# A change to a kernel

A Trainium2 kernel in Tile. Each change is traced through the code before it is run; then its result is given, and at the end why.

## The kernel

This version passes the check below.

~~~python
from contextlib import ExitStack
from itertools import chain
import concourse.bass as bass
import concourse.tile as tile
from concourse import mybir
from concourse.masks import make_identity
from concourse._compat import with_exitstack
F32 = mybir.dt.float32
BF16 = mybir.dt.bfloat16
F16 = mybir.dt.float16
F32R = mybir.dt.float32r
AF = mybir.ActivationFunctionType
ALU = mybir.AluOpType
AX = mybir.AxisListType
LN_EPS = 1e-5
ATT_EPS = 1e-6
MIN_SCALE = 1e-12
BLK = 16
ONE = 2.0**-14
TO_512 = 2.0**32
SHORT = 1.0 - 2.0**-13
STEP = 2.0**12
DOWN = 1.0 - 3 * 2.0**-24
@with_exitstack
def kernel_body(
    ctx: ExitStack,
    tc: tile.TileContext,
    x: bass.AP,
    wq: bass.AP,
    bq: bass.AP,
    wk: bass.AP,
    bk: bass.AP,
    wv: bass.AP,
    bv: bass.AP,
    gamma: bass.AP,
    w_gate: bass.AP,
    w_up: bass.AP,
    w_down: bass.AP,
    out: bass.AP,
):
    nc = tc.nc
    B, C, L = x.shape
    FF = w_gate.shape[0]
    P = 128
    T = 2
    GT = T * P
    NG = C // GT
    N = B * NG
    KC = L // P
    NB = FF // 64
    HF = T * FF
    NIC = HF // P
    CB = P // BLK
    NS = NIC + T * L // P
    I32 = mybir.dt.int32
    U16 = mybir.dt.uint16
    ctx.enter_context(tc.manual_schedule())
    const = ctx.enter_context(tc.tile_pool(name="const", bufs=1))
    small = ctx.enter_context(tc.tile_pool(name="small", bufs=3))
    tok = ctx.enter_context(tc.tile_pool(name="tok", bufs=1))
    alg = ctx.enter_context(tc.tile_pool(name="alg", bufs=1))
    ps_tp = ctx.enter_context(tc.tile_pool(name="ps_tp", bufs=2, space=bass.MemoryType.PSUM))
    ps_gu = ctx.enter_context(tc.tile_pool(name="ps_gu", bufs=3, space=bass.MemoryType.PSUM))
    ps_od = ctx.enter_context(tc.tile_pool(name="ps_od", bufs=1, space=bass.MemoryType.PSUM))
    dram = ctx.enter_context(tc.tile_pool(name="dram", bufs=2, space=bass.MemoryType.DRAM))
    ps_at = ctx.enter_context(tc.tile_pool(name="ps_at", bufs=1, space=bass.MemoryType.PSUM))
    ps_gr = ctx.enter_context(tc.tile_pool(name="ps_gr", bufs=1, space=bass.MemoryType.PSUM))
    def group_of(t: bass.AP, n: int) -> bass.AP:
        b, g = divmod(n, NG)
        return t[b, g * GT : (g + 1) * GT, :].rearrange("(p t) d -> p t d", t=T)
    x_sb = {}
    def load_x(n: int):
        if n < N:
            xt = tok.tile([P, T, L], F32, tag="x", name=f"x_{n}", bufs=5)
            nc.sync.dma_start(xt, group_of(x, n))
            x_sb[n] = xt
    x_last = {}
    def reload_x(n: int, tag: str = "xl"):
        if 0 <= n < N:
            x_last[n] = tok.tile([P, T, L], F32, tag=tag, name=f"xl_{n}", bufs=2)
            nc.sync.dma_start(x_last[n], group_of(x, n))
    chunks = [(j0, min(4, NB - j0)) for j0 in range(0, NB, 4)]
    wgu_n = []
    load_x(0)
    for j0, nb in chunks:
        tag, bufs = ("h", 3) if len(wgu_n) < 2 else ("hqt", 1)
        w = tok.tile([P, HF], F32, tag=tag, name=f"wgu_n{j0}", bufs=bufs)
        rows = slice(j0 * 64, (j0 + nb) * 64)
        for p0, part, queue in ((0, w_gate, nc.sync if j0 else nc.scalar), (64, w_up, nc.sync)):
            queue.dma_start(
                w[p0 : p0 + 64, 0 : nb * L].rearrange("p (j k) -> p j k", k=L),
                part[rows, :].rearrange("(j p) k -> p j k", p=64),
            )
        wgu_n.append(w)
        load_x(len(wgu_n))
    wqk_n = const.tile([P, 2, KC, L], F32, tag="wqk_n", name="wqk_n")
    nc.sync.dma_start(wqk_n[:, 0], wq.rearrange("(t p) k -> p t k", p=P))
    nc.sync.dma_start(wqk_n[:, 1], wk.rearrange("(t p) k -> p t k", p=P))
    wv_sb = const.tile([P, KC, L + 2], F32, tag="wv", name="wv_sb")
    for i in range(2):
        o = i * (P + 1)
        nc.sync.dma_start(
            wv_sb[:, :, o : o + P], wv[:, i * P : (i + 1) * P].rearrange("(t p) k -> p t k", p=P)
        )
    bqk_col = const.tile([P, 2 * KC], F32, tag="bqk", name="bqk_col")
    nc.sync.dma_start(bqk_col[:, 0:KC], bq.rearrange("(c p) -> p c", p=P))
    nc.sync.dma_start(bqk_col[:, KC:], bk.rearrange("(c p) -> p c", p=P))
    nc.sync.dma_start(wv_sb[:, :, P], bv.rearrange("(c p) -> p c", p=P))
    gam = const.tile([P, 1], F32, tag="gam", name="gam")
    nc.sync.dma_start(gam, gamma.partition_broadcast(P))
    load_x(4)
    wd_n = tok.tile([P, NS * P], F32, tag="se", name="wd_n", bufs=2)[:, 0:HF]
    nc.sync.dma_start(
        wd_n.rearrange("p (t i) -> p t i", t=KC), w_down.rearrange("(t p) i -> p t i", p=P)
    )
    load_x(5)
    load_x(6)
    ident = const.tile([P, P], F32, tag="ident", name="ident")
    make_identity(nc, ident)
    ident16 = const.tile([P, P], BF16, tag="ident16", name="ident16")
    nc.scalar.copy(ident16, ident)
    nc.gpsimd.memset(wv_sb[:, :, L + 1 : L + 2], 1.0)
    xns = []
    for i in range(4):
        xn = const.tile([P, T, L + 1], F32, tag=f"xn{i}", name=f"xn{i}")
        nc.gpsimd.memset(xn[:, :, L : L + 1], 1.0)
        xns.append(xn)
    nc.scalar.activation(small.tile([P, 1], F32, tag="warm", name="warm"), ident[:, 0:1], AF.Silu)
    def largest(sc: bass.AP, src: bass.AP):
        nc.vector.tensor_reduce(
            sc, src.rearrange("p a (n k) -> p a n k", k=BLK), AX.X, ALU.max, apply_absolute_value=True
        )
    def inverse(sc: bass.AP, nm: str, turned=None) -> bass.AP:
        n = sc.shape[1]
        tag = "invw" if turned is None else "inv"
        inv = small.tile([P, NS * CB], F32, tag=tag, name=f"inv_{nm}", bufs=2)[:, 0:n]
        nc.vector.tensor_scalar(sc, sc, 1.0 / 6.0, MIN_SCALE, ALU.mult, ALU.max)
        if turned is None:
            nc.vector.reciprocal(inv, sc)
        else:
            nc.vector.reciprocal(inv.rearrange("p (g b) -> p g b", b=CB), turned)
        return inv
    def over(y: bass.AP, src: bass.AP, inv: bass.AP):
        a, n = src.shape[1], inv.shape[1]
        nc.vector.scalar_tensor_tensor(
            y.rearrange("p (a n k) -> p a n k", a=a, k=BLK),
            src.rearrange("p a (n k) -> p a n k", k=BLK),
            DOWN,
            inv.rearrange("p (a n) -> p a n", a=a).unsqueeze(3).to_broadcast([P, a, n // a, BLK]),
            ALU.mult,
            ALU.mult,
        )
    def scaled(src: bass.AP, y: bass.AP, nm: str, multiplier=nc.vector):
        a = src.shape[1]
        n = y.shape[1] // BLK
        sc = small.tile([P, NIC * CB], F32, tag="sch", name=f"sc_{nm}")[:, 0:n]
        largest(sc, src)
        inv = inverse(sc, nm)
        if multiplier is nc.vector:
            over(y, src, inv)
        else:
            nc.vector.tensor_scalar(inv, inv, DOWN, None, ALU.mult)
            multiplier.tensor_tensor(
                y.rearrange("p (a n k) -> p a n k", a=a, k=BLK),
                src.rearrange("p a (n k) -> p a n k", k=BLK),
                inv.rearrange("p (a n) -> p a n", a=a).unsqueeze(3).to_broadcast([P, a, n // a, BLK]),
                ALU.mult,
            )
        return sc, y, nm
    def short(y: bass.AP, nm: str):
        return short_part(grid_tile(y, nm), y, 0, y.shape[1])
    def grid_tile(y: bass.AP, nm: str):
        if nm[0] in "gd":
            t = tok.tile([P, NS * P], F32, tag="y", name=f"t_{nm}", bufs=1).bitcast(F16)
        else:
            t = tok.tile([P, NS * P], F16, tag="t", name=f"t_{nm}", bufs=2)
        return t[:, 0 : y.shape[1]]
    def short_part(t: bass.AP, y: bass.AP, lo: int, hi: int):
        upper = y.bitcast(BF16).rearrange("p (f two) -> p f two", two=2)[:, :, 1]
        nc.scalar.activation(t[:, lo:hi], upper[:, lo:hi], AF.Copy, scale=ONE * (1.0 + 2.0**-8))
        return t
    def on_grid(t: bass.AP, nm: str):
        q = t.bitcast(U16)
        nc.vector.tensor_scalar(q, q, TO_512, -TO_512, ALU.add, ALU.add)
        return t
    def rounded(state, t) -> bass.AP:
        sc, y, nm = state
        q = on_grid(t, nm)
        nc.vector.tensor_tensor(
            y.rearrange("p (n k) -> p n k", k=BLK),
            q.rearrange("p (n k) -> p n k", k=BLK),
            sc.unsqueeze(2).to_broadcast([P, sc.shape[1], BLK]),
            ALU.mult,
        )
        return y
    def inv_sqrt_first(v: bass.AP, nm: str):
        shape = list(v.shape)
        y = small.tile(shape, F32, tag=f"isq_y{shape}", name=f"isq_y_{nm}")
        r = small.tile(shape, F32, tag=f"isq_r{shape}", name=f"isq_r_{nm}")
        nc.vector.tensor_scalar(y.bitcast(I32), v.bitcast(I32), 1, None, ALU.logical_shift_right)
        nc.vector.tensor_scalar(
            y.bitcast(I32), y.bitcast(I32), -1.0, float(0x5F3759DF), ALU.mult, ALU.add
        )
        return y, r
    def inv_sqrt_steps(dst: bass.AP, v: bass.AP, y: bass.AP, r: bass.AP):
        for i in range(3):
            nc.gpsimd.tensor_tensor(r, y, y, ALU.mult)
            nc.gpsimd.tensor_tensor(r, r, v, ALU.mult)
            nc.gpsimd.tensor_scalar(r, r, -0.5, 1.5, ALU.mult, ALU.add)
            nc.gpsimd.tensor_tensor(y if i < 2 else dst, y, r, ALU.mult)
    def inv_sqrt(dst: bass.AP, v: bass.AP, nm: str):
        y, r = inv_sqrt_first(v, nm)
        for i in range(3):
            nc.vector.tensor_tensor(r, y, y, ALU.mult)
            nc.vector.scalar_tensor_tensor(r, r, -0.5, v, ALU.mult, ALU.mult)
            nc.vector.scalar_tensor_tensor(y if i < 2 else dst, r, 1.5, y, ALU.add, ALU.mult)
    stats, xnt, xqt, hs, gates = {}, {}, {}, {}, {}
    grams, whole, ready = {}, {}, {}
    def statistics(*ns: int):
        ns = [n for n in ns if n < N]
        if not ns:
            return
        K = T * len(ns)
        mv = small.tile([P, 3 * T, 2], F32, tag="mv", name=f"mv_{ns[0]}")[:, 0:K, :]
        st = small.tile([P, 3 * T, 6], F32, tag="bn", name=f"bn_{ns[0]}", bufs=2)[:, 0:K, :]
        for i, n in enumerate(ns):
            for t in range(T):
                nc.vector.bn_stats(st[:, i * T + t, :], x_sb[n][:, t, :])
        for i in range(K):
            nc.vector.bn_aggr(mv[:, i, :], st[:, i, :])
        ve = small.tile([P, 3 * T], F32, tag="ve", name=f"ve_{ns[0]}", bufs=2)[:, 0:K]
        nc.vector.tensor_scalar(ve, mv[:, :, 1], LN_EPS, None, ALU.add)
        return ns, mv, ve, inv_sqrt_first(ve, f"ln{ns[0]}")
    pair = {}
    def sums_of(n: int):
        if n >= N:
            return
        if n % 2:
            pair["ns"] = []
            for tag in ("total", "minus", "square"):
                pair[tag] = small.tile([P, 2 * T], F32, tag=tag, name=f"{tag}_{n}", bufs=2)
        i = len(pair["ns"]) * T
        pair["ns"].append(n)
        total, minus, square = (pair[tag][:, i : i + T] for tag in ("total", "minus", "square"))
        xn = xns[n % len(xns)]
        for t in range(T):
            nc.scalar.activation(xn[:, t, 0:L], x_sb[n][:, t, :], AF.Copy, accum_out=total[:, t : t + 1])
            yield
        nc.scalar.activation(minus, total, AF.Copy, scale=-1.0 / L)
        for t in range(T):
            nc.scalar.activation(
                xn[:, t, 0:L],
                x_sb[n][:, t, :],
                AF.Square,
                bias=minus[:, t : t + 1],
                accum_out=square[:, t : t + 1],
            )
            yield
    def deviation_steps():
        ns = pair["ns"]
        K = T * len(ns)
        minus, square = pair["minus"][:, 0:K], pair["square"][:, 0:K]
        v, y, r, rstd, shift = (
            small.tile([P, 2 * T], F32, tag=f"{tag}p", name=f"{tag}p_{ns[0]}")[:, 0:K]
            for tag in ("ve", "isq_y", "isq_r", "rstd", "shift")
        )
        nc.vector.tensor_scalar(v, square, 1.0 / L, LN_EPS, ALU.mult, ALU.add)
        yield
        nc.vector.tensor_scalar(y.bitcast(I32), v.bitcast(I32), 1, None, ALU.logical_shift_right)
        yield
        nc.vector.tensor_scalar(
            y.bitcast(I32), y.bitcast(I32), -1.0, float(0x5F3759DF), ALU.mult, ALU.add
        )
        yield
        for i in range(3):
            nc.vector.tensor_tensor(r, y, y, ALU.mult)
            yield
            nc.vector.scalar_tensor_tensor(r, r, -0.5, v, ALU.mult, ALU.mult)
            yield
            nc.vector.scalar_tensor_tensor(y if i < 2 else rstd, r, 1.5, y, ALU.add, ALU.mult)
            yield
        nc.vector.tensor_tensor(shift, minus, rstd, ALU.mult)
        for i, n in enumerate(ns):
            part = slice(i * T, (i + 1) * T)
            stats[n] = rstd[:, part], shift[:, part]
    def deviations(state):
        if state is None:
            return
        ns, mv, ve, first = state
        K = T * len(ns)
        rstd = small.tile([P, 3 * T], F32, tag="rstd", name=f"rstd_{ns[0]}")[:, 0:K]
        shift = small.tile([P, 3 * T], F32, tag="shift", name=f"shift_{ns[0]}")[:, 0:K]
        nc.gpsimd.tensor_scalar(shift, mv[:, :, 0], -1.0, None, ALU.mult)
        inv_sqrt_steps(rstd, ve, *first)
        nc.gpsimd.tensor_tensor(shift, shift, rstd, ALU.mult)
        for i, n in enumerate(ns):
            part = slice(i * T, (i + 1) * T)
            stats[n] = rstd[:, part], shift[:, part]
    def normalize(n: int):
        if n >= N:
            return
        rstd, shift = stats.pop(n)
        for t in range(T):
            nc.scalar.activation(
                xns[n % len(xns)][:, t, 0:L],
                x_sb[n][:, t, :],
                AF.Identity,
                scale=rstd[:, t : t + 1],
                bias=shift[:, t : t + 1],
            )
    def evict(dst: bass.AP, src: bass.AP):
        nc.scalar.copy(dst, src)
    def evict_over_one(dst: bass.AP, src: bass.AP):
        nc.scalar.activation(dst, src, AF.Copy, scale=1.0 / ONE)
    def gram_step(n: int):
        if n >= N:
            return
        b, g = divmod(n, NG)
        if g == 0:
            grams[b] = ps_gr.tile([P, 512], F32, tag="gram", name=f"gram_{b}")
        xn = xns[n % len(xns)]
        for t in range(T):
            for c, o in ((0, 0), (1, L + 1)):
                nc.tensor.matmul(
                    grams[b][:, o : o + L + 1 - c * P],
                    xn[:, t, c * P : (c + 1) * P],
                    xn[:, t, c * P : L + 1],
                    start=(g == 0 and t == 0 and c == 0),
                    stop=(g == NG - 1 and t == T - 1),
                    skip_group_check=True,
                )
    def turn_xn(n: int):
        if n >= N:
            return
        xn = xns[n % len(xns)]
        tp = ps_tp.tile([P, 512], F32, tag="tp", name=f"tp_xn{n}")
        for c in range(KC):
            for t in range(T):
                o = c * GT + t * P
                nc.tensor.transpose(tp[:, o : o + P], xn[:, t, c * P : (c + 1) * P], ident)
        xt = tok.tile([P, KC, GT], F32, tag="xnt", name=f"xnt_{n}", bufs=10)
        evict(xt.rearrange("p c t -> p (c t)"), tp)
        xnt[n] = xt
    def tokens(n: int) -> bass.AP:
        return xns[n % len(xns)][:, :, 0:L]
    def scale_x(n: int):
        y = tok.tile([P, T * L], F32, tag="f", name=f"y_x{n}", bufs=2)
        return scaled(tokens(n), y, f"x{n}")
    SPLIT = 5, 5, 6
    def turn_xq(n: int, xq: bass.AP):
        tp = ps_tp.tile([P, 512], F32, tag="tp", name=f"tp_xq{n}")
        for o in range(0, T * L, P):
            nc.tensor.transpose(tp[:, o : o + P], xq[:, o : o + P], ident)
        xq = tok.tile([P, T, KC, P], F32, tag=f"xq{n % 3}", name=f"xqt_{n}", bufs=2)
        evict_over_one(xq.rearrange("p t c k -> p (t c k)"), tp)
        xqt[n] = None, None, None, xq
    scales, there_sc, spread_sc, turned = {}, {}, {}, {}
    def scale_h(n: int, m: int = N):
        ng = NS if m < N else NIC
        scales[n] = small.tile([P, NS * CB], F32, tag="scs", name=f"scs_{n}", bufs=2)[:, 0 : ng * CB]
        sc = scales[n].rearrange("p (b g) -> p g b", b=CB)
        src = hs.pop(n).rearrange("p (t f) -> p t f", t=T)
        largest(sc[:, 0:NIC, :], src)
        if m < N:
            largest(sc[:, NIC:, :], tokens(m))
        inv = inverse(scales[n], f"h{n}", sc)
        y = tok.tile([P, NS * P], F32, tag="y", name=f"y_h{n}", bufs=1)[:, 0 : ng * P]
        over(y[:, 0:HF], src, inv[:, 0 : NIC * CB])
        if m < N:
            over(y[:, HF:], tokens(m), inv[:, NIC * CB :])
        return y
    def turn_scales(key):
        sc = scales.pop(key)
        n = sc.shape[1]
        tp = ps_tp.tile([P, 512], F32, tag="tp", name=f"tp_sc{key}")
        nc.tensor.transpose(tp[0:n, 0:P], sc, ident)
        st = small.tile([P, P], F32, tag="sct", name=f"sct_{key}", bufs=2)
        evict_over_one(st[0:n, :], tp[0:n, 0:P])
        there = dram.tile([NS * CB, P], F32, tag="there", name=f"there_{key}")
        nc.sync.dma_start(there[0:n, :], st[0:n, :])
        there_sc[key] = there, n
    def spread_scales(key, tag: str = "se"):
        there, n = there_sc.pop(key)
        most = NS * P if tag == "se" else HF
        se = tok.tile([P, most], F32, tag=tag, name=f"se_{key}", bufs=2 if tag == "se" else 3)[:, 0 : n * BLK]
        nc.sync.dma_start(
            se,
            there[0:n, :]
            .rearrange("(b g) t -> b (g t)", b=CB)
            .unsqueeze(1)
            .to_broadcast([CB, BLK, n * BLK]),
        )
        spread_sc[key] = se
    def turn_chunks(q: bass.AP, g0: int, g1: int, nm: str) -> bass.AP:
        tp = ps_tp.tile([P, 1024], BF16, tag="tp", name=f"tp_q{nm}_{g0}")
        for g in range(g0, g1):
            o = (g - g0) * P
            nc.tensor.transpose(tp[:, o : o + P], q[:, g * P : (g + 1) * P].bitcast(BF16), ident16)
        return tp[:, 0 : (g1 - g0) * P].bitcast(F16)
    def rescale_x(n: int, key: int):
        f = tok.tile([P, T * L], F32, tag="f", name=f"f_{n}", bufs=2)
        nc.vector.tensor_tensor(f, turn_chunks(turned[key], NIC, NS, f"x{n}"), spread_sc[key][:, HF:], ALU.mult)
        return f
    def part(n: int, i: int):
        return tok.tile([P, T * L], F32R, tag=f"xq{i}", name=f"xq{i}_{n}", bufs=2)
    def part_a(n: int, f: bass.AP):
        a = part(n, 0)
        nc.scalar.activation(a, f, AF.Copy, scale=SHORT)
        xqt[n] = [a]
    def part_b(n: int, f: bass.AP):
        b = part(n, 1)
        nc.vector.tensor_tensor(b, f, xqt[n][0].bitcast(F32), ALU.subtract)
        xqt[n].append(b)
    def part_m(n: int, f: bass.AP):
        a, b = xqt[n]
        m = part(n, 2)
        nc.vector.scalar_tensor_tensor(m, b.bitcast(F32), -STEP, a.bitcast(F32), ALU.mult, ALU.add)
        xqt[n] = [z.rearrange("p (t c k) -> p t c k", t=T, c=KC) for z in (a, b, m, f)]
    def rescale_h(n: int, tag: str = "hqt"):
        ht = tok.tile([P, HF], F32, tag=tag, name=f"hqt_{n}", bufs=1 if tag == "hqt" else 3)
        hqt[n] = ht.rearrange("p (g t) -> p g t", t=P)
        q = turned.pop(n)
        for g0, g1 in ((0, 8), (8, NIC)):
            cols = slice(g0 * P, g1 * P)
            nc.vector.tensor_tensor(
                ht[:, cols], turn_chunks(q, g0, g1, f"h{n}"), spread_sc[n][:, cols], ALU.mult
            )
        spread_sc.pop(n)
    def gu_begin(n: int, t: int, i: int):
        j0, nb = chunks[i]
        if n not in hs:
            hs[n] = tok.tile([P, HF], F32, tag="h", name=f"h_{n}", bufs=3)
        gu = ps_gu.tile([P, 512], F32, tag="gu", name=f"gu_{n}_{t}_{i}")
        split = n >= SPLIT[i]
        if not split:
            pairs = [(xqt[n][3][:, t, c, :], wp[i, c][:, 0 : nb * P]) for c in range(KC)]
        else:
            cols = slice(j0 * P, (j0 + nb) * P)
            pairs = [(xqt[n][k][:, t, c, :], wgu[k][:, c, cols]) for k in range(2) for c in range(KC)]
        for k, (x_k, w_k) in enumerate(pairs):
            nc.tensor.matmul(
                gu[:, : nb * P], x_k, w_k, start=(k == 0), stop=(k == len(pairs) - 1), skip_group_check=True
            )
        if split:
            nc.scalar.activation(gu[:, : nb * P], gu[:, : nb * P], AF.Copy, scale=1.0 + 1.0 / STEP)
        return n, t, i, gu
    def gu_end(state, direct: bool = False):
        n, t, i, gu = state
        j0, nb = chunks[i]
        if n >= SPLIT[i]:
            cols = slice(j0 * P, (j0 + nb) * P)
            for c in range(KC):
                nc.tensor.matmul(
                    gu[:, : nb * P],
                    xqt[n][2][:, t, c, :],
                    wgu[2][:, c, cols],
                    start=False,
                    stop=(c == KC - 1),
                    skip_group_check=True,
                )
        pair = gu[:, : nb * P].rearrange("p (j s f) -> p j s f", s=2, f=64)
        si = tok.tile([P, 4, 64], F32, tag="si", name=f"si_{n}_{t}_{i}", bufs=3)
        nc.scalar.activation(si[:, :nb, :], pair[:, :, 0, :], AF.Silu)
        o = t * FF + j0 * 64
        h = hs[n][:, o : o + nb * 64].rearrange("p (j f) -> p j f", f=64)
        if direct:
            return h, si[:, :nb, :], pair[:, :, 1, :]
        up = tok.tile([P, 4, 64], F32, tag="up", name=f"up_{n}_{t}_{i}", bufs=3)
        nc.scalar.copy(up[:, :nb, :], pair[:, :, 1, :])
        nc.gpsimd.tensor_tensor(h, si[:, :nb, :], up[:, :nb, :], ALU.mult)
    def times_up(state):
        if state is not None:
            nc.vector.tensor_tensor(*state, ALU.mult)
    def gate_up(n: int, t: int, i: int):
        gu_end(gu_begin(n, t, i))
    hqt, ods = {}, {}
    def down(n: int, part: int, parts: int = 2, banks=None):
        half = NIC // T
        t, i = divmod(part, parts)
        if n not in ods:
            ods[n] = ps_od.tile([P, T, L], F32, tag="od", name=f"dn_{n}")
        size = (half + 1) // parts
        for i in range(i * size, (i + 1) * size):
            nc.tensor.matmul(
                ods[n][:, t, :],
                hqt[n][:, t * half + i, :],
                wdt[:, t * (half + 1) + i, :],
                start=(i == 0),
                stop=(i == half),
            )
    def gate_of(n: int):
        gates[n] = tok.tile([P, T, L], F32, tag="gate", name=f"gate_{n}", bufs=6)
        nc.scalar.activation(gates[n], ods.pop(n), AF.Silu)
        hqt.pop(n)
    zero = alg.tile([P, 512], BF16, tag="zero", name="zero")
    nc.gpsimd.memset(zero, 0.0)
    opened = {}
    def open_bank(pool, tag: str):
        od = pool.tile([P, 512], F32, tag=tag, name=f"zero_{tag}")
        nc.tensor.matmul(od, zero[:, 0:P], zero, start=True, stop=True)
        opened[tag] = od
    def keep_busy(count: int):
        for _ in range(count):
            nc.tensor.matmul(opened["at"], zero[:, 0:P], zero, start=True, stop=True)
    def preset(n: int, pool=ps_at, tag: str = "at"):
        m_b = whole[n // NG][1]
        ready[n] = pool.tile([P, T, L], F32, tag=tag, name=f"at_{n}")
        nc.scalar.copy(ready[n], m_b.unsqueeze(1).to_broadcast([P, T, L]))
    def attend(n: int, t: int):
        M = whole[n // NG][0]
        for c in range(KC):
            nc.tensor.matmul(
                ready[n][:, t, :],
                xnt[n][:, c, t * P : (t + 1) * P],
                M[:, c, :],
                start=False,
                stop=(c == KC - 1),
                skip_group_check=True,
            )
    def gated(n: int, od):
        nc.vector.tensor_tensor(gates[n], gates[n], od, ALU.mult)
    def finish(n: int, adder):
        if n < 0:
            return
        gate = gates.pop(n)
        adder.tensor_tensor(gate, gate, x_last.pop(n), ALU.add)
        to_store.append((n, gate))
    to_store = []
    def store():
        while to_store:
            n, gate = to_store.pop()
            nc.sync.dma_start(group_of(out, n), gate)
    def spread_rows(dst: bass.AP, t: bass.AP, nm: str):
        ps = ps_tp.tile([P, 512], F32, tag="tp", name=f"pb_{nm}")
        for c in range(KC):
            nc.tensor.transpose(
                ps[:, c * P : (c + 1) * P], t[:, c : c + 1].to_broadcast([P, P]), ident
            )
        evict(dst, ps[:, 0:L])
    def attention(b: int):
        gram = grams[b]
        S = alg.tile([P, KC, L + 1], F32, tag="S", name=f"S_{b}")
        evict(S[:, 0, :], gram[:, 0 : L + 1])
        evict(S[:, 1, P : L + 1], gram[:, L + 1 : L + 2 + P])
        yield
        ps = ps_tp.tile([P, 512], F32, tag="tp", name=f"pS_{b}")
        nc.tensor.transpose(ps[:, 0:P], S[:, 0, P:L], ident)
        evict(S[:, 1, 0:P], ps[:, 0:P])
        u_b = alg.tile([P, L], F32, tag="row", name=f"ub_{b}", bufs=2)
        spread_rows(u_b, S[:, :, L], f"u{b}")
        yield
        n2 = small.tile([P, 2 * KC], F32, tag="n2", name=f"n2_{b}", bufs=1)
        ru = small.tile([P, 2 * KC], F32, tag="ru", name=f"ru_{b}", bufs=1)
        Q = alg.tile([P, KC, L], F32, tag="Q", name=f"Q_{b}")
        yield
        xs = []
        for i, (pool, tag) in enumerate(
            ((ps_od, "od"), (ps_gu, "gu"), (ps_tp, "tp"), (ps_tp, "tp"))
        ):
            ps = pool.tile([P, 512], F32, tag=tag, name=f"px_{b}_{i}")
            for k in range(KC):
                nc.tensor.matmul(
                    ps[:, 0 : L + 1],
                    wqkt[:, k, i * P : (i + 1) * P],
                    S[:, k, :],
                    start=(k == 0),
                    stop=(k == KC - 1),
                )
            xs.append(ps)
        yield
        for i, ps in enumerate(xs):
            s, t = divmod(i, KC)
            prod = alg.tile([P, L], F32, tag="G1", name=f"prod_{b}_{i}")
            nc.vector.scalar_tensor_tensor(
                prod,
                ps[:, 0:L],
                1.0,
                wqk_n[:, s, t, :],
                ALU.mult,
                ALU.mult,
                accum_out=n2[:, i : i + 1],
            )
            nc.vector.tensor_copy(ru[:, i : i + 1], ps[:, L : L + 1])
            if s == 0:
                nc.vector.scalar_tensor_tensor(
                    Q[:, t, :], u_b, bqk_col[:, i : i + 1], ps[:, 0:L], ALU.mult, ALU.add
                )
        r = small.tile([P, 2 * KC], F32, tag="r", name=f"r_{b}", bufs=1)
        nc.vector.tensor_tensor(r, ru, nb_col, ALU.add)
        nc.vector.tensor_tensor(ru, ru, r, ALU.add)
        nc.vector.tensor_tensor(ru, ru, bqk_col, ALU.mult)
        nc.vector.tensor_tensor(n2, n2, ru, ALU.add)
        inv = small.tile([P, 2 * KC], F32, tag="invn", name=f"inv_{b}", bufs=1)
        yield
        inv_sqrt(inv, n2, f"n{b}")
        nc.vector.tensor_tensor(r, r, inv, ALU.mult)
        yield
        for t in range(KC):
            nc.vector.tensor_scalar(Q[:, t, :], Q[:, t, :], inv[:, t : t + 1], None, ALU.mult)
        yield
        yield
        yield
        ps = ps_tp.tile([P, KC, L], F32, tag="tp", name=f"pq_{b}")
        for k in range(KC):
            for t in range(KC):
                nc.tensor.transpose(
                    ps[:, k, t * P : (t + 1) * P], Q[:, t, k * P : (k + 1) * P], ident
                )
        R = alg.tile([P, KC, L], F32, tag="S", name=f"R_{b}")
        evict(R, ps)
        yield
        r_b = alg.tile([P, L], F32, tag="row", name=f"rb_{b}", bufs=2)
        spread_rows(r_b, r[:, 0:KC], f"r{b}")
        ps = ps_tp.tile([P, KC, L], F32, tag="tp", name=f"pa_{b}")
        for c in range(KC):
            j = slice(L + c * P, L + (c + 1) * P)
            for k in range(KC):
                nc.tensor.matmul(
                    ps[:, c, :], wqkt[:, k, j], R[:, k, :], start=(k == 0), stop=(k == KC - 1)
                )
        yield
        G1 = alg.tile([P, KC, L], F32, tag="G1", name=f"G1_{b}")
        for c in range(KC):
            i = KC + c
            nc.vector.scalar_tensor_tensor(
                G1[:, c, :], r_b, bqk_col[:, i : i + 1], ps[:, c, :], ALU.mult, ALU.add
            )
            nc.vector.tensor_scalar(
                G1[:, c, :], G1[:, c, :], inv[:, i : i + 1], 1.0, ALU.mult, ALU.add
            )
        yield
        pts = []
        for t in range(KC):
            ps = ps_tp.tile([P, 512], F32, tag="tp", name=f"pm_{b}_{t}")
            for k in range(KC):
                nc.tensor.matmul(
                    ps[:, 0 : L + 2],
                    G1[:, k, t * P : (t + 1) * P],
                    wv_sb[:, k, :],
                    start=(k == 0),
                    stop=(k == KC - 1),
                )
            pts.append(ps)
        tg = small.tile([P, KC], F32, tag="tg", name=f"tg_{b}", bufs=1)
        for t, ps in enumerate(pts):
            nc.vector.scalar_tensor_tensor(
                tg[:, t : t + 1], r[:, t : t + 1], ATT_EPS, ps[:, L + 1 : L + 2], ALU.mult, ALU.add
            )
        nc.vector.reciprocal(tg, tg)
        nc.vector.tensor_scalar(tg, tg, gam, None, ALU.mult)
        MT = alg.tile([P, KC, L + 1], F32, tag="Q", name=f"MT_{b}")
        for t, ps in enumerate(pts):
            d = slice(t * (P + 1), t * (P + 1) + P)
            rest = slice(0, P + 1) if t else slice(P, L + 1)
            nc.vector.scalar_tensor_tensor(
                MT[:, t, d], ps[:, d], tg[:, t : t + 1], ident, ALU.mult, ALU.add
            )
            nc.vector.tensor_scalar(MT[:, t, rest], ps[:, rest], tg[:, t : t + 1], None, ALU.mult)
        yield
        yield
        ps = ps_tp.tile([P, KC, L], F32, tag="tp", name=f"pM_{b}")
        for k in range(KC):
            o = k * (P + 1)
            for t in range(KC):
                nc.tensor.transpose(ps[:, k, t * P : (t + 1) * P], MT[:, t, o : o + P], ident)
        M = alg.tile([P, KC, L], F32, tag="M", name=f"M_{b}", bufs=1)
        evict(M, ps)
        m_b = alg.tile([P, L], F32, tag="mrow", name=f"mb_{b}", bufs=1)
        spread_rows(m_b, MT[:, :, P], f"m{b}")
        whole[b] = M, m_b
    wgu = [const.tile([P, KC, NB * P], F32R, tag=f"wgu{i}", name=f"wgu{i}") for i in range(3)]
    wp = {}
    def scale_gu(i: int, multiplier):
        y = wgu_n[i][:, 0 : chunks[i][1] * L]
        return scaled(y.unsqueeze(1), y, f"gu{i}", multiplier)
    def turn_gu(i: int, wz):
        j0, nb = chunks[i]
        for c in range(KC):
            tp = ps_tp.tile([P, 512], F32, tag="tp", name=f"tp_gu{j0}_{c}")
            for j in range(nb):
                nc.tensor.transpose(
                    tp[:, j * P : (j + 1) * P], wz[:, j * L + c * P : j * L + (c + 1) * P], ident
                )
            wp[i, c] = tok.tile([P, 512], F32, tag="gate", name=f"wp_{i}_{c}", bufs=6)
            evict_over_one(wp[i, c][:, : nb * P], tp[:, : nb * P])
    def split_gu(i: int):
        j0, nb = chunks[i]
        cols = slice(j0 * P, (j0 + nb) * P)
        rest = [
            alg.tile([P, 512], F32, tag=tag, name=f"rest_{i}_{tag}", bufs=1)[:, 0 : nb * P] for tag in ("M", "G1")
        ]
        c_, d_, m_ = ([w[:, c, cols] for c in range(KC)] for w in wgu)
        for c in range(KC):
            nc.scalar.activation(c_[c], wp[i, c][:, 0 : nb * P], AF.Copy, scale=SHORT)
            nc.gpsimd.tensor_tensor(rest[c], wp[i, c][:, 0 : nb * P], c_[c].bitcast(F32), ALU.subtract)
        yield
        for c in range(KC):
            nc.scalar.activation(d_[c], rest[c], AF.Copy, scale=STEP)
            nc.gpsimd.tensor_tensor(rest[c], d_[c].bitcast(F32), c_[c].bitcast(F32), ALU.subtract)
        yield
        for c in range(KC):
            nc.scalar.activation(m_[c], rest[c], AF.Copy, scale=1.0 / STEP)
        yield
    wdt = const.tile([P, NIC + 1, L], F32, tag="wdt", name="wdt")
    def turn_d(wdz):
        half = NIC // T
        H = P // 2
        ends = small.tile([P, KC, P], F32, tag="ends", name="ends", bufs=1)
        w3 = wdz.rearrange("p (t f) -> p t f", t=KC)
        nc.scalar.copy(ends[:, :, 0:H], w3[:, :, FF - H : FF])
        nc.scalar.copy(ends[:, :, H:P], w3[:, :, 0:H])
        nc.gpsimd.memset(wdt[H:P, half, :], 0.0)
        nc.gpsimd.memset(wdt[0:H, half + 1, :], 0.0)
        for i in range(0, NIC - 1, 2):
            tp = ps_tp.tile([P, 512], F32, tag="tp", name=f"tp_d{i}")
            at = [i + k if i + k < half else i + k + 2 for k in range(2)]
            for k in range(2):
                f0 = at[k] * P if at[k] < half else (at[k] - half - 2) * P + H
                for t in range(KC):
                    nc.tensor.transpose(
                        tp[:, k * L + t * P : k * L + (t + 1) * P], w3[:, t, f0 : f0 + P], ident
                    )
            if at[1] == at[0] + 1:
                evict_over_one(wdt[:, at[0] : at[0] + 2, :].rearrange("p i n -> p (i n)"), tp)
            else:
                for k in range(2):
                    evict_over_one(wdt[:, at[k], :], tp[:, k * L : (k + 1) * L])
            yield
        tp = ps_tp.tile([P, 512], F32, tag="tp", name="tp_d")
        for t in range(KC):
            nc.tensor.transpose(tp[:, t * P : (t + 1) * P], ends[:, t, :], ident)
        evict_over_one(wdt[0:H, half, :], tp[0:H, 0:L])
        evict_over_one(wdt[H:P, half + 1, :], tp[H:P, 0:L])
        yield
    wqkt = const.tile([P, KC, 2 * L], F32, tag="wqkt", name="wqkt")
    def turn_qk():
        for c in range(KC):
            tp = ps_tp.tile([P, 512], F32, tag="tp", name=f"tp_qk{c}")
            for s in range(2):
                for t in range(KC):
                    o = s * L + t * P
                    nc.tensor.transpose(
                        tp[:, o : o + P], wqk_n[:, s, t, c * P : (c + 1) * P], ident
                    )
            evict(wqkt[:, c, :], tp)
    nb_col = const.tile([P, 2 * KC], F32, tag="nb", name="nb_col")
    def spread_biases():
        nc.gpsimd.tensor_scalar(nb_col, bqk_col, float(C), None, ALU.mult)
    def short_of(state):
        return short(state[1], state[2])
    def pieces(n: int, i: int):
        for t in range(T):
            gate_up(n, t, i)
    open_bank(ps_at, "at")
    deviations(statistics(0))
    w0 = scale_gu(0, nc.vector)
    normalize(0)
    tw = short_of(w0)
    moments = statistics(1)
    s_x = scale_x(0)
    deviations(moments)
    tx = short_of(s_x)
    gram_step(0)
    turn_xn(0)
    keep_busy(9)
    wz = rounded(w0, tw)
    normalize(1)
    xz = rounded(s_x, tx)
    turn_gu(0, wz)
    turn_xq(0, xz)
    w1 = scale_gu(1, nc.gpsimd)
    s_x = scale_x(1)
    moments = statistics(2)
    gate_up(0, 0, 0)
    tx = short_of(s_x)
    tw = short_of(w1)
    gate_up(0, 1, 0)
    deviations(moments)
    gram_step(1)
    turn_xn(1)
    keep_busy(5)
    turn_xq(1, rounded(s_x, tx))
    w2 = scale_gu(2, nc.gpsimd)
    pieces(1, 0)
    wz = rounded(w1, tw)
    normalize(2)
    tw = short_of(w2)
    turn_gu(1, wz)
    moments = statistics(3)
    s_x = scale_x(2)
    deviations(moments)
    tx = short_of(s_x)
    gram_step(2)
    turn_xn(2)
    pieces(0, 1)
    wz = rounded(w2, tw)
    normalize(3)
    pieces(1, 1)
    turn_xq(2, rounded(s_x, tx))
    s_x = scale_x(3)
    tx = short_of(s_x)
    moments = statistics(4, 5, 6)
    pieces(2, 0)
    gram_step(3)
    turn_xn(3)
    xz = rounded(s_x, tx)
    deviations(moments)
    turn_gu(2, wz)
    wd = scaled(wd_n.unsqueeze(1), wd_n, "d")
    pieces(2, 1)
    normalize(4)
    pieces(0, 2)
    td = short_of(wd)
    turn_xq(3, xz)
    s_x = scale_x(4)
    tx = short_of(s_x)
    pieces(1, 2)
    wdz = rounded(wd, td)
    turn_qk()
    wd_turns = turn_d(wdz)
    parts = split_gu(0)
    next(parts)
    pieces(2, 2)
    next(parts)
    load_x(7)
    load_x(8)
    load_x(9)
    y_h = scale_h(0)
    normalize(5)
    gate_up(3, 0, 0)
    next(wd_turns)
    next(wd_turns)
    gate_up(3, 1, 0)
    th = short(y_h, "h0")
    next(wd_turns)
    next(wd_turns)
    gram_step(4)
    turn_xn(4)
    for _ in wd_turns:
        pass
    turn_scales(0)
    spread_scales(0)
    turn_xq(4, rounded(s_x, tx))
    turned[0] = on_grid(th, "h0")
    next(parts)
    gate_up(3, 0, 1)
    gate_up(3, 1, 1)
    y_h = scale_h(1, 5)
    normalize(6)
    th = short(y_h, "h1")
    deviations(statistics(7, 8))
    spread_biases()
    gate_up(3, 0, 2)
    gate_up(3, 1, 2)
    gram_step(5)
    turn_xn(5)
    turn_scales(1)
    rescale_h(0)
    spread_scales(1)
    turned[1] = on_grid(th, "h1")
    def downs(n: int):
        for q in range(2 * T):
            down(n, q)
        gate_of(n)
    def attends(*ns: int):
        for i in ns:
            for t in range(T):
                attend(i, t)
    def close(f: int):
        gated(f, ready.pop(f))
        finish(f, nc.gpsimd)
    att = None
    def turn():
        if att:
            next(att, None)
    DIRECT = 0, 1, 2, 3
    late = []
    small_ones = iter(())
    def little(count: int = 1):
        for _ in range(count):
            next(small_ones, None)
    for s in range(3, N - 1):
        load_x(s + 7)
        reload_x(s - 7)
        f = s - 7
        more_x = s + 3 < N
        parts_x = 4 < s + 2 < N
        pairs = [(s + 1, t, i) for i in range(len(chunks)) for t in range(T)]
        for _ in parts:
            pass
        if s < 2 + len(chunks):
            parts = split_gu(s - 2)
            next(parts)
        turn()
        u0 = gu_begin(*pairs[0])
        if s % 2 and s > 3 and s + 4 < N:
            small_ones = deviation_steps()
        sums = sums_of(s + 6)
        for h in late:
            times_up(h)
        if parts_x and s > 3:
            xs = rescale_x(s + 2, s - 2)
        y_h = scale_h(s - 1, s + 3)
        little(3)
        th = grid_tile(y_h, f"h{s - 1}")
        def shorts():
            short_part(th, y_h, 0, FF)
            short_part(th, y_h, FF, HF)
            if more_x:
                short_part(th, y_h, HF, NS * P)
        gram_step(s + 3)
        if more_x and (s + 3) % NG == NG - 1:
            att = attention((s + 3) // NG)
        turn()
        if s > 3:
            down(s - 3, 0)
        u1 = gu_begin(*pairs[1])
        next(sums, None)
        h0 = gu_end(u0, s > 3 and 0 in DIRECT)
        next(sums, None)
        if s > 3:
            shorts()
        times_up(h0)
        if s > 3:
            down(s - 3, 1)
        if f > 0:
            close(f - 1)
        if s > 3:
            turn_scales(s - 1)
            spread_scales(s - 1)
        u2 = gu_begin(*pairs[2])
        if s == 3:
            h1 = gu_end(u1)
            shorts()
        little(3)
        if s > 3:
            h1 = gu_end(u1, 1 in DIRECT)
        if parts_x and s > 3:
            part_a(s + 2, xs)
        times_up(h1)
        little(2)
        turn()
        down(s - 3, 0 if s == 3 else 2)
        down(s - 3, 1 if s == 3 else 3)
        q = on_grid(th, f"h{s - 1}")
        little(20)
        turned[s - 1] = q
        if f >= 0:
            preset(f)
        u3 = gu_begin(*pairs[3])
        if s == 3:
            down(0, 2)
            down(0, 3)
            turn_scales(2)
            spread_scales(2)
        gate_of(s - 3)
        h2 = gu_end(u2, s > 3 and 2 in DIRECT)
        times_up(h2)
        if parts_x and s > 3:
            part_b(s + 2, xs)
            part_m(s + 2, xs)
        u4 = gu_begin(*pairs[4])
        h3 = gu_end(u3, s > 3 and 3 in DIRECT)
        if parts_x and s == 3:
            xs = rescale_x(s + 2, s - 2)
            part_a(s + 2, xs)
        times_up(h3)
        rescale_h(s - 2)
        if parts_x and s == 3:
            part_b(s + 2, xs)
            part_m(s + 2, xs)
        if f >= 0:
            attend(f, 0)
        next(parts, None)
        u5 = gu_begin(*pairs[5])
        h4 = gu_end(u4, s > 3 and 4 in DIRECT)
        normalize(s + 4)
        next(sums, None)
        next(sums, None)
        if f >= 0:
            attend(f, 1)
        h5 = gu_end(u5, s > 3 and 5 in DIRECT)
        late = h4, h5
        turn()
        turn_xn(s + 3)
        store()
        turn()
    n = N - 1
    f = n - 7
    banks = (ps_at, "at"), (ps_gr, "gram"), (ps_gu, "gu"), (ps_gu, "gu"), (ps_gu, "gu")
    for h in late:
        times_up(h)
    turn()
    for bank in banks[1:]:
        open_bank(*bank)
    close(f - 1)
    store()
    reload_x(f)
    reload_x(f + 1)
    reload_x(f + 2, "f")
    for i in range(f + 3, N):
        x_last[i] = x_sb[i]
    y_h = scale_h(n - 1)
    for i in range(5):
        preset(f + i, *banks[i])
    th = short(y_h, f"h{n - 1}")
    downs(n - 3)
    turn_scales(n - 1)
    attends(f)
    rescale_h(n - 2, tag="h")
    spread_scales(n - 1)
    turned[n - 1] = on_grid(th, f"h{n - 1}")
    downs(n - 2)
    y_h = scale_h(n)
    th = short(y_h, f"h{n}")
    close(f)
    store()
    attends(f + 1, f + 2)
    turn_scales(n)
    spread_scales(n, "h")
    turned[n] = on_grid(th, f"h{n}")
    attends(f + 3, f + 4)
    preset(f + 5, *banks[0])
    rescale_h(n - 1)
    close(f + 1)
    close(f + 2)
    close(f + 3)
    store()
    preset(f + 6, *banks[1])
    preset(f + 7, *banks[2])
    attends(f + 5)
    downs(n - 1)
    close(f + 4)
    store()
    attends(f + 6, f + 7)
    rescale_h(n, tag="h")
    close(f + 5)
    close(f + 6)
    store()
    gate = tok.tile([P, T, L], F32, tag="gate", name=f"gate_{n}", bufs=6)
    for t in range(T):
        for q in range(2):
            down(n, t * 2 + q)
        nc.scalar.activation(gate[:, t, :], ods[n][:, t, :], AF.Silu)
        nc.vector.tensor_tensor(gate[:, t, :], gate[:, t, :], ready[n][:, t, :], ALU.mult)
        nc.vector.tensor_tensor(gate[:, t, :], gate[:, t, :], x_last[n][:, t, :], ALU.add)
        nc.sync.dma_start(group_of(out, n)[:, t, :], gate[:, t, :])
_INS = [
    'L0_attn_x',
    'L0_attn_Wq',
    'L0_attn_bq',
    'L0_attn_Wk',
    'L0_attn_bk',
    'L0_attn_Wv',
    'L0_attn_bv',
    'L0_attn_gamma',
    'L0_ffn_w_gate',
    'L0_ffn_w_up',
    'L0_ffn_w_down',
]
_OUTS = [((4, 2048, 256), 'float32')]
def kernel(**inputs):
    import numpy as _np
    import concourse.bacc as _bacc
    import concourse.tile as _tile
    from concourse import mybir as _mybir
    from concourse.bass_utils import run_bass_kernel_spmd as _run
    nc = _bacc.Bacc("TRN2", target_bir_lowering=False, num_devices=1)
    arrays, args = {}, []
    for name in _INS:
        a = _np.ascontiguousarray(inputs[name])
        arrays[f"in_{name}_dram"] = a
        args.append(nc.dram_tensor(f"in_{name}_dram", a.shape, _mybir.dt.from_np(a.dtype), kind="ExternalInput").ap())
    for i, (shape, dtype) in enumerate(_OUTS):
        dt = _mybir.dt.from_np(_np.dtype(dtype))
        args.append(nc.dram_tensor(f"out_{i}_dram", shape, dt, kind="ExternalOutput").ap())
    with _tile.TileContext(nc) as tc:
        kernel_body(tc, *args)
    r = _run(nc, [arrays], core_ids=[0])
    got = tuple(r.results[0][f"out_{i}_dram"] for i in range(len(_OUTS)))
    return got[0]
~~~

## The check

Each version is built for the chip and then run in the instruction-level simulator with its race detector on. The run must end, and the outputs must be finite and agree with the reference within bounds. A version can fail by a data race, a semaphore race, a deadlock, NaN or inf, wrong values, a read of memory that it has not written, or a refusal by the build. The simulator fills memory that was never written with NaN and refuses most reads of bytes that still belong to an earlier tile. Tile gives a tile its slot at its first write; tiles of one tag take their slots in the order in which the code first writes them, while other ready work may be reordered; a deadlock over slots is found when the kernel is built.

## Change 1, to the kernel above

~~~diff
--- before.py
+++ after.py
@@ -474,20 +474,47 @@
     def gate_up(n: int, t: int, i: int):
         gu_end(gu_begin(n, t, i))
     hqt, ods = {}, {}
+    over_lower = {}
+    def part_middle(n: int, engine):
+        H = P // 2
+        middle = hqt[n][:, NIC // T, :]
+        both = tok.tile([P, T, P], F32R, tag="both", name=f"both_{n}", bufs=1)
+        sides = slice(0, H), slice(H, P)
+        for t in range(T):
+            nc.scalar.activation(both[sides[t], t, :], middle[sides[t], :], AF.Copy, scale=SHORT)
+        for t in range(T):
+            engine.tensor_tensor(
+                both[sides[1 - t], t, :],
+                middle[sides[t], :],
+                both[sides[t], t, :].bitcast(F32),
+                ALU.subtract,
+            )
+        over_lower[n] = both
     def down(n: int, part: int, parts: int = 2, banks=None):
         half = NIC // T
         t, i = divmod(part, parts)
         if n not in ods:
             ods[n] = ps_od.tile([P, T, L], F32, tag="od", name=f"dn_{n}")
         size = (half + 1) // parts
-        for i in range(i * size, (i + 1) * size):
+        for i in range(i * size, min((i + 1) * size, half)):
             nc.tensor.matmul(
                 ods[n][:, t, :],
-                hqt[n][:, t * half + i, :],
-                wdt[:, t * (half + 1) + i, :],
+                hqt[n][:, t * (half + 1) + i, :],
+                wdt[:, t * half + i, :],
                 start=(i == 0),
-                stop=(i == half),
-            )
+                stop=False,
+                skip_group_check=True,
+            )
+        if i == half - 1:
+            for k in range(2):
+                nc.tensor.matmul(
+                    ods[n][:, t, :],
+                    over_lower[n][:, t, :],
+                    wde[:, k, t, :],
+                    start=False,
+                    stop=(k == 1),
+                    skip_group_check=True,
+                )
     def gate_of(n: int):
         gates[n] = tok.tile([P, T, L], F32, tag="gate", name=f"gate_{n}", bufs=6)
         nc.scalar.activation(gates[n], ods.pop(n), AF.Silu)
@@ -546,9 +573,9 @@
         ps = ps_tp.tile([P, 512], F32, tag="tp", name=f"pS_{b}")
         nc.tensor.transpose(ps[:, 0:P], S[:, 0, P:L], ident)
         evict(S[:, 1, 0:P], ps[:, 0:P])
+        yield
         u_b = alg.tile([P, L], F32, tag="row", name=f"ub_{b}", bufs=2)
         spread_rows(u_b, S[:, :, L], f"u{b}")
-        yield
         n2 = small.tile([P, 2 * KC], F32, tag="n2", name=f"n2_{b}", bufs=1)
         ru = small.tile([P, 2 * KC], F32, tag="ru", name=f"ru_{b}", bufs=1)
         Q = alg.tile([P, KC, L], F32, tag="Q", name=f"Q_{b}")
@@ -701,36 +728,33 @@
         for c in range(KC):
             nc.scalar.activation(m_[c], rest[c], AF.Copy, scale=1.0 / STEP)
         yield
-    wdt = const.tile([P, NIC + 1, L], F32, tag="wdt", name="wdt")
+    wdt = const.tile([P, NIC - 1, L], F32, tag="wdt", name="wdt")
+    wde = const.tile([P, 2, T, L], F32R, tag="wde", name="wde")
     def turn_d(wdz):
         half = NIC // T
         H = P // 2
-        ends = small.tile([P, KC, P], F32, tag="ends", name="ends", bufs=1)
         w3 = wdz.rearrange("p (t f) -> p t f", t=KC)
-        nc.scalar.copy(ends[:, :, 0:H], w3[:, :, FF - H : FF])
-        nc.scalar.copy(ends[:, :, H:P], w3[:, :, 0:H])
-        nc.gpsimd.memset(wdt[H:P, half, :], 0.0)
-        nc.gpsimd.memset(wdt[0:H, half + 1, :], 0.0)
         for i in range(0, NIC - 1, 2):
             tp = ps_tp.tile([P, 512], F32, tag="tp", name=f"tp_d{i}")
-            at = [i + k if i + k < half else i + k + 2 for k in range(2)]
             for k in range(2):
-                f0 = at[k] * P if at[k] < half else (at[k] - half - 2) * P + H
+                f0 = (i + k) * P if i + k < half else (i + k - half) * P + H
                 for t in range(KC):
                     nc.tensor.transpose(
                         tp[:, k * L + t * P : k * L + (t + 1) * P], w3[:, t, f0 : f0 + P], ident
                     )
-            if at[1] == at[0] + 1:
-                evict_over_one(wdt[:, at[0] : at[0] + 2, :].rearrange("p i n -> p (i n)"), tp)
-            else:
-                for k in range(2):
-                    evict_over_one(wdt[:, at[k], :], tp[:, k * L : (k + 1) * L])
+            evict_over_one(wdt[:, i : i + 2, :].rearrange("p i n -> p (i n)"), tp)
             yield
         tp = ps_tp.tile([P, 512], F32, tag="tp", name="tp_d")
-        for t in range(KC):
-            nc.tensor.transpose(tp[:, t * P : (t + 1) * P], ends[:, t, :], ident)
-        evict_over_one(wdt[0:H, half, :], tp[0:H, 0:L])
-        evict_over_one(wdt[H:P, half + 1, :], tp[H:P, 0:L])
+        for k, f0 in enumerate((FF - H, 0)):
+            ends = small.tile([P, KC, P], F32, tag="ends", name=f"ends_{k}", bufs=1)
+            for o in (0, H):
+                nc.scalar.copy(ends[:, :, o : o + H], w3[:, :, f0 : f0 + H])
+            for t in range(KC):
+                nc.tensor.transpose(tp[:, k * L + t * P : k * L + (t + 1) * P], ends[:, t, :], ident)
+        all_ends = alg.tile([P, KC, L], F32, tag="Q", name="all_ends")
+        evict_over_one(all_ends.rearrange("p k n -> p (k n)"), tp)
+        nc.scalar.activation(wde[:, 0], all_ends, AF.Copy, scale=SHORT)
+        nc.gpsimd.tensor_tensor(wde[:, 1], all_ends, wde[:, 0].bitcast(F32), ALU.subtract)
         yield
     wqkt = const.tile([P, KC, 2 * L], F32, tag="wqkt", name="wqkt")
     def turn_qk():
@@ -856,6 +880,7 @@
     turn_xn(5)
     turn_scales(1)
     rescale_h(0)
+    part_middle(0, nc.gpsimd)
     spread_scales(1)
     turned[1] = on_grid(th, "h1")
     def downs(n: int):
@@ -966,6 +991,7 @@
             part_a(s + 2, xs)
         times_up(h3)
         rescale_h(s - 2)
+        part_middle(s - 2, nc.gpsimd)
         if parts_x and s == 3:
             part_b(s + 2, xs)
             part_m(s + 2, xs)
@@ -1008,6 +1034,7 @@
     turn_scales(n - 1)
     attends(f)
     rescale_h(n - 2, tag="h")
+    part_middle(n - 2, nc.vector)
     spread_scales(n - 1)
     turned[n - 1] = on_grid(th, f"h{n - 1}")
     downs(n - 2)
@@ -1022,6 +1049,7 @@
     attends(f + 3, f + 4)
     preset(f + 5, *banks[0])
     rescale_h(n - 1)
+    part_middle(n - 1, nc.vector)
     close(f + 1)
     close(f + 2)
     close(f + 3)
@@ -1034,6 +1062,7 @@
     store()
     attends(f + 6, f + 7)
     rescale_h(n, tag="h")
+    part_middle(n, nc.vector)
     close(f + 5)
     close(f + 6)
     store()
~~~

### Trace

1. The hunks, in order.
 - New `part_middle`: new tag `both` in `tok` (bufs=1, F32R `[P, T, P]`), written by ACT and by GpSimd or Vector; reads chunk `NIC // T` of `hqt[n]`.
 - `down`: new chunk indices into `hqt` and `wdt`, plus two F32R matmuls into the `od` bank.
 - `attention`: a `yield` moves ahead of `u_b`.
 - `wdt` shrinks from NIC+1 to NIC-1 chunks; new const `wde` `[P, 2, T, L]` F32R; `turn_d` is rewritten, with tags `ends`, `Q` and `tp`.
 - Five calls of `part_middle` follow `rescale_h` calls.

2. Numbers. x is `(4, 2048, 256)`, so NG=8, N=32 and KC=2. FF is not printed. Three chunks of at most four, with the old middle chunk split at 64 and old `size = (half + 1) // 2` covering half+1, give NB=11 and FF=704: NIC=11, half=5, HF=1408, NS=15.

3. `down` indices. For t=0, part 0 runs `range(0, min(3, 5))`, i=0..2, and part 1 runs `range(3, min(6, 5))`, i=3,4. They read hqt 0..4 and wdt 0..4. For t=1, hqt is 6+i, 6..10, and wdt is 5+i, 5..9. Chunk 5 holds token half 0's features 640..703 in partitions 0–63 and half 1's features 0..63 in 64–127. Is `i == half - 1` met once per t? After part 0, i is 2; after part 1, i is 4. It fires exactly once, after the full-precision terms.

4. Weights in `turn_d`. i runs 0,2,4,6,8. Chunk 0 has f0=0 and chunk 4 f0=512. Chunk 5 has f0=64, matching hqt 6 (flat 768, minus 704, is 64). Chunk 9 has f0=576, ending at 704. The mixed pair at i=4 is adjacent in the new `wdt`, so one eviction of 512 columns is right. All ten chunks are written. There are five yields and a sixth; four `next` calls and the closing `for` consume them before the loop.

5. The ends. k=0 takes f0=640 and k=1 takes f0=0. Each copies the same 64 features into both halves of `ends`, so after transposition partitions 0–63 and 64–127 hold the same weights. `tp` columns `k * L + t * P` fill 0..511 completely. `all_ends[:, k]` is therefore the weight for token half t=k, so `wde[:, 0]` is its high part indexed by t, and `wde[:, 1]` the remainder. Every byte of `wde` is written before `down(0, 1)`.

6. Does `ends` with bufs=1 lock up? `ends_1`'s ACT copies wait for the two PE transposes of `ends_0`, issued before them. These need `ends_0` and a `tp` slot, whose earlier eviction precedes on ACT. No cycle. `all_ends` takes tag `Q` before `Q_0`; its readers are the ACT and GpSimd lines in the same step. Its 2048 bytes fit under `MT`'s 2056.

7. The arithmetic. For t=0, `both[0:64, 0]` is the high part and `both[64:128, 0]` is the remainder of the same 64 rows; for t=1 the halves swap. Contracting 128 partitions against duplicated weights gives (hi+lo)·w_hi, then (hi+lo)·w_lo. That sums to middle·w. Remainders are near 2^-12 of the value; F32R rounding of them should sit near the fp32 level, though the Trainium skill does not state F32R's width. The old zero halves vanish because the other token half's rows are no longer in the operand.

8. PSUM flags. t=0 starts with `start=(i == 0)`, and its last F32R matmul is in part 1. t=1's start in part 2 clears the bits of the bank, as the Trainium skill's PSUM page says of `first_mm`. By then t=0 needs no further accumulation, and the data stay. Matmuls complete in program order, so the sum is whole. The 256-column outputs fit in the one bank.

9. Operand legality. Both inputs of each subtraction start at `sides[t]`, partition 0 or 64, so the different-quadrant hang of two SBUF inputs does not arise on Vector. The output starts 64 partitions away. Vector's different-quadrant restriction concerns inputs. For GpSimd, the skill describes core k serving its 16 partitions of an instruction and does not say whether an output may start elsewhere than the input. GpSimd writing an F32R output is also new here; `part_b` does so on Vector only. Neither is shown to be refused. All operands are SBUF.

10. Slot life of `both`. In iteration s all four `down(s - 3, ...)` calls precede `part_middle(s - 2, ...)`. At s=3, `down(0, 2)` and `down(0, 3)` come before `rescale_h(1)`; at s=17, down(14) precedes part_middle(15); at s=30, down(27) precedes part_middle(28). Tail: `downs(28)`, part_middle(29), `downs(29)`, part_middle(30), `downs(30)`, part_middle(31), `down(31)`. Every down has its `both` written, and the prior tile's readers are already issued, so the wait for the slot points backwards.

11. Could the new reads of `hqt` cross the next `rescale_h`? ACT and GpSimd/Vector readers are tracked accesses of the tile, so the single slot is not refilled until they finish. The GpSimd readers wait for ACT copies, which wait for DVE's `rescale_h`, all issued earlier. Later DVE work may wait on them, but nothing they need comes after it.

12. Moved `yield`. The yield count is unchanged. `u_b` reads S after `evict(S[:, 1, 0:P], ...)`, and is first used three stages on in `Q[:, t, :]`. Its `tp` tile is still evicted inside `spread_rows`.

13. Space, added with 32-byte rounding per tile.
 - const: 4096+2080+32+32+512+256+8320+33792+10240+4096+4096+32 = 67584.
 - tok: x 10240, xl 4096, h 16896, hqt 5632, se 15360, y 7680, t 7680, xnt 20480, f 4096, xq 12288, gate 12288, si and up 6144, both 1024 = 123904.
 - alg: 12352.
 - small: sch 1056, inverses 1920, scs 960, sct 1024, ends 1024, the small columns 2272 = 8256.
 - Total 212096 against about 208 KiB. About 900 bytes remain; growth was 3072. It fits, with no room for much hidden reservation.

14. Forecast. No certain fault was met. The riskiest new access is GpSimd's 64-partition-shifted write of the `both` remainder, read by the F32R matmul; the distinct destinations `sides[1 - t]` and the same-start inputs close its addressing, and the down-before-`part_middle` order closes its reuse. Residual doubt is a build refusal over space or the F32R output from GpSimd. A pass is expected.

Verdict before the run: it passes the check (chance of passing: 80 in 100).

### Result

The version passed the check.

## Why change 1 passed

A near version deadlocked:

~~~text
DeadlockException: Deadlock detected!
Tile all_ends_787 (needed by I-788, InstActivation from kernel.py::314) is waiting for a slot of tag 'G1' of pool 'alg' (bufs=1); all of that tag's slots are held by rest_0_G1_676.
Tile tp_xq4_801 (needed by I-802, InstMatmult from kernel.py::353) is waiting for a slot of tag 'tp' of pool 'ps_tp' (bufs=2); all of that tag's slots are held by tp_d_776, tp_sc0_791.
If the tiles on a line above must be live at the same time, raise bufs= for their tag or give some of them another tag.
  line 1106, in kernel: with _tile.TileContext(nc) as tc:
~~~

From that version to this one:

~~~diff
--- before.py
+++ after.py
@@ -752,5 +752,5 @@
             for t in range(KC):
                 nc.tensor.transpose(tp[:, k * L + t * P : k * L + (t + 1) * P], ends[:, t, :], ident)
-        all_ends = alg.tile([P, KC, L], F32, tag="G1", name="all_ends")
+        all_ends = alg.tile([P, KC, L], F32, tag="Q", name="all_ends")
         evict_over_one(all_ends.rearrange("p k n -> p (k n)"), tp)
         nc.scalar.activation(wde[:, 0], all_ends, AF.Copy, scale=SHORT)
~~~

The near version broke at the slot for `all_ends`. `split_gu(0)` is advanced twice before the tail of `turn_d` runs. Its third step, which last reads `rest` through `nc.scalar.activation(m_[c], rest[c], AF.Copy, scale=1.0 / STEP)`, comes only at the `next(parts)` after `turned[0] = on_grid(th, "h0")`. `for _ in wd_turns: pass` comes earlier, so the tiles of tags `M` and `G1` are still held when `all_ends` is first written.

The passing version writes `all_ends = alg.tile([P, KC, L], F32, tag="Q", name="all_ends")`. Tag `Q` has no earlier tile; `Q_0` comes later, in `attention`, so this tile needs no wait.

In the near version the tag was `G1`, with `bufs=1`. The message names I-788, an InstActivation (the eviction into `all_ends`, which is its first write), waiting on `rest_0_G1_676`. The last reader of that tile is a later ACT instruction, and `tc.manual_schedule()` makes ACT issue its instructions in the order written, so the wait closes on itself. The message's second line follows: `tp_d_776` stays unevicted, and the eviction of `tp_sc0_791` sits behind it on ACT. The deciding rule, one slot with its release later in the same queue, comes from the code and the message.

The trace in hindsight. The forecast was right. Step 6 decided it: "`all_ends` takes tag `Q` before `Q_0`" is true, though it did not set tag `G1`, still held by `rest`, beside it. Step 12 is false in "first used three stages on": after the change, two yields lie between `spread_rows(u_b, ...)` and the use in `Q[:, t, :]`; three was the count before it. The sums of step 13 recount to 212096 bytes of about 208 KiB. The result settles that the build takes this space and GpSimd's F32R output into the other partition half, and that the values agree. How the shifted GpSimd write behaves on a chip is not run.

To carry over. When a new tile borrows a one-slot tag, list which generator steps still hold that tag at its first write, and check that the holder's last reader is not later on the queue of the engine that writes the new tile.
